# GNN layer pair (attention then three GIN layers): moving the start-up zeroing of the node padding and the table-zero source from GpSimd to Vector

A Trainium2 kernel in raw Bass, reviewed for correctness before it was run.

## The reference

~~~python
import numpy as np
import jax
import jax.numpy as jnp
def _softmax(x, axis=-1):
    return jax.nn.softmax(x, axis=axis)
def _gelu(x):
    return jax.nn.gelu(x, approximate=True)
def _silu(x):
    return jax.nn.silu(x)
def _sigmoid(x):
    return jax.nn.sigmoid(x)
def _layernorm(x, axis=-1, eps=1e-05):
    m = jnp.mean(x, axis=axis, keepdims=True)
    v = jnp.var(x, axis=axis, keepdims=True)
    return (x - m) / jnp.sqrt(v + eps)
def _scatter_add(tgt, idx, src, axis=0):
    return tgt.at[idx].add(src)
def _segment_sum(src, seg, n):
    return jax.ops.segment_sum(src, seg, n)
kernel_name = 'mk_gnn_preln_d2_gnn_r8_2fd842'
def setup_inputs(seed: int=0):
    np.random.seed(seed)
    _w = jnp.asarray
    def _rec_inputs():
        import jax
        import jax.numpy as jnp
        _gk = jax.random.key(seed)
        x = -0.000202 + 1 * jax.random.normal(jax.random.fold_in(_gk, 1), (6250, 128), jnp.float32)
        src = jax.random.randint(jax.random.fold_in(_gk, 2), (200000,), 0, 6250, jnp.int32)
        dst = jax.random.randint(jax.random.fold_in(_gk, 3), (200000,), 0, 6250, jnp.int32)
        _o = jnp.argsort(dst, stable=True)
        src = src[_o]
        dst = dst[_o]
        edge_attr_128 = -5.16925e-05 + 1.00005 * jax.random.normal(jax.random.fold_in(_gk, 12), (200000, 128), jnp.float32)
        edge_weight = jax.random.uniform(jax.random.fold_in(_gk, 14), (200000,), jnp.float32, 0.0, 1)
        return (x, src, dst, edge_attr_128, edge_weight)
    x, src, dst, edge_attr_128, edge_weight = _rec_inputs()
    def _L0_gnn_setup():
        import jax, jax.numpy as jnp
        import numpy as np
        N = 6250
        E = 200000
        D_IN = 128
        D_OUT = 128
        ALPHA = 0.2
        key = jax.random.key(seed)
        k1, k2, k3, k4, k5, k6 = jax.random.split(key, 6)
        stdv_w = 1.0 / np.sqrt(D_OUT)
        stdv_a = 1.0 / np.sqrt(2 * D_OUT)
        x = jax.random.normal(k1, (N, D_IN), dtype=jnp.float32)
        W = jax.random.uniform(k2, (D_IN, D_OUT), minval=-stdv_w, maxval=stdv_w, dtype=jnp.float32)
        a = jax.random.uniform(k3, (1, 2 * D_OUT), minval=-stdv_a, maxval=stdv_a, dtype=jnp.float32)
        adj_vals = jax.random.uniform(k4, (E,), dtype=jnp.float32)
        edge_index = jnp.stack([jax.random.randint(k5, (E,), 0, N, dtype=jnp.int32), jax.random.randint(k6, (E,), 0, N, dtype=jnp.int32)], axis=0)
        return {'x': x, 'W': W, 'a': a, 'adj_vals': adj_vals, 'edge_index': edge_index}
    _L0_gnn_all = _L0_gnn_setup()
    _L0_gnn_in = {k: v for k, v in _L0_gnn_all.items() if k in ('W', 'a')}
    del _L0_gnn_all
    def _L1_gnn_setup():
        import jax, jax.numpy as jnp
        import numpy as np
        N_NODES = 6250
        N_EDGES = 100000
        D = 128
        L = 3
        BN_EPS = 1e-05
        def _bn(h, gamma, beta):
            m = h.mean(axis=0)
            v = h.var(axis=0)
            return gamma * (h - m) * jax.lax.rsqrt(v + BN_EPS) + beta
        key = jax.random.key(seed)
        ks = jax.random.split(key, 12)
        x = jax.random.normal(ks[0], (N_NODES, D), dtype=jnp.float32)
        edge_index = jax.random.randint(ks[1], (2, N_EDGES), 0, N_NODES, dtype=jnp.int64)
        edge_attr = jax.random.normal(ks[2], (N_EDGES, D), dtype=jnp.float32)
        batch = jnp.zeros((N_NODES,), dtype=jnp.int64)
        s = 1.0 / np.sqrt(D)
        W1 = jax.random.uniform(ks[3], (L, D, D), jnp.float32, -s, s)
        b1 = jax.random.uniform(ks[4], (L, D), jnp.float32, -s, s)
        g_mlp = jnp.ones((L, D), jnp.float32)
        be_mlp = jnp.zeros((L, D), jnp.float32)
        W2 = jax.random.uniform(ks[5], (L, D, D), jnp.float32, -s, s)
        b2 = jax.random.uniform(ks[6], (L, D), jnp.float32, -s, s)
        g_out = jnp.ones((L, D), jnp.float32)
        be_out = jnp.zeros((L, D), jnp.float32)
        return {'x': x, 'edge_index': edge_index, 'edge_attr': edge_attr, 'batch': batch, 'W1': W1, 'b1': b1, 'g_mlp': g_mlp, 'be_mlp': be_mlp, 'W2': W2, 'b2': b2, 'g_out': g_out, 'be_out': be_out}
    _L1_gnn_all = _L1_gnn_setup()
    _L1_gnn_in = {k: v for k, v in _L1_gnn_all.items() if k in ('W1', 'b1', 'g_mlp', 'be_mlp', 'W2', 'b2', 'g_out', 'be_out')}
    del _L1_gnn_all
    return {'x': x, 'src': src, 'dst': dst, 'edge_attr_128': edge_attr_128, 'edge_weight': edge_weight, 'L0_gnn_W': _L0_gnn_in['W'], 'L0_gnn_a': _L0_gnn_in['a'], 'L1_gnn_W1': _L1_gnn_in['W1'], 'L1_gnn_b1': _L1_gnn_in['b1'], 'L1_gnn_g_mlp': _L1_gnn_in['g_mlp'], 'L1_gnn_be_mlp': _L1_gnn_in['be_mlp'], 'L1_gnn_W2': _L1_gnn_in['W2'], 'L1_gnn_b2': _L1_gnn_in['b2'], 'L1_gnn_g_out': _L1_gnn_in['g_out'], 'L1_gnn_be_out': _L1_gnn_in['be_out']}
def reference(x, src, dst, edge_attr_128, edge_weight, L0_gnn_W, L0_gnn_a, L1_gnn_W1, L1_gnn_b1, L1_gnn_g_mlp, L1_gnn_be_mlp, L1_gnn_W2, L1_gnn_b2, L1_gnn_g_out, L1_gnn_be_out):
    import jax
    import jax.numpy as jnp
    def _L0_gnn_ref(x, W, a, adj_vals, edge_index):
        import jax, jax.numpy as jnp
        import numpy as np
        N = 6250
        E = 200000
        D_IN = 128
        D_OUT = 128
        ALPHA = 0.2
        h = x @ W
        src = edge_index[0]
        dst = edge_index[1]
        a_src, a_dst = (a[0, :D_OUT], a[0, D_OUT:])
        score = h[src] @ a_src + h[dst] @ a_dst
        edge_e = jnp.exp(-jax.nn.leaky_relu(score, negative_slope=ALPHA)) * adj_vals
        e_rowsum = jax.ops.segment_sum(edge_e, src, num_segments=N)[:, None]
        h_prime = jax.ops.segment_sum(edge_e[:, None] * h[dst], src, num_segments=N)
        zero_row = e_rowsum == 0.0
        e_rowsum = jnp.where(zero_row, 1.0, e_rowsum)
        h_prime = jnp.where(zero_row, h, h_prime)
        h_prime = h_prime / e_rowsum
        return jax.nn.elu(h_prime)
    def _L1_gnn_ref(x, edge_index, edge_attr, batch, W1, b1, g_mlp, be_mlp, W2, b2, g_out, be_out):
        import jax, jax.numpy as jnp
        import numpy as np
        N_NODES = 6250
        N_EDGES = 100000
        D = 128
        L = 3
        BN_EPS = 1e-05
        def _bn(h, gamma, beta):
            m = h.mean(axis=0)
            v = h.var(axis=0)
            return gamma * (h - m) * jax.lax.rsqrt(v + BN_EPS) + beta
        src, dst = (edge_index[0], edge_index[1])
        for i in range(L):
            msg = jax.nn.relu(x[src] + edge_attr)
            aggr = jax.ops.segment_sum(msg, dst, num_segments=N_NODES)
            h = x + aggr
            h = h @ W1[i] + b1[i]
            h = jax.nn.relu(_bn(h, g_mlp[i], be_mlp[i]))
            h = h @ W2[i] + b2[i]
            h = _bn(h, g_out[i], be_out[i])
            if i != L - 1:
                h = jax.nn.relu(h)
            x = h
        return x
    edge_index = jnp.stack([src, dst])
    batch0 = jnp.zeros((6250,), jnp.int32)
    h = jnp.maximum(_layernorm(x, axis=-1), 0.0)
    x = x + _L0_gnn_ref(h, L0_gnn_W, L0_gnn_a, edge_weight, edge_index)
    h = jnp.maximum(_layernorm(x, axis=-1), 0.0)
    x = x + _L1_gnn_ref(h, edge_index, edge_attr_128, batch0, L1_gnn_W1, L1_gnn_b1, L1_gnn_g_mlp, L1_gnn_be_mlp, L1_gnn_W2, L1_gnn_b2, L1_gnn_g_out, L1_gnn_be_out)
    return x
_drawn_inputs = setup_inputs
def setup_inputs(seed=0):
    import zlib
    import numpy as np
    out = dict(_drawn_inputs(seed))
    spreads = {'L1_gnn_g_mlp': (1.0, 0.2),
     'L1_gnn_be_mlp': (0.0, 0.1),
     'L1_gnn_g_out': (1.0, 0.2),
     'L1_gnn_be_out': (0.0, 0.1)}
    factors = {'L0_gnn_a': 8.0, 'L1_gnn_b1': 8.0, 'L1_gnn_b2': 8.0}
    for name, (base, spread) in spreads.items():
        noise = np.random.default_rng([zlib.crc32(name.encode()), seed]).standard_normal(out[name].shape)
        drawn = base * np.exp(spread * noise) if base else spread * noise
        out[name] = jnp.asarray(drawn.astype(out[name].dtype))
    for name, factor in factors.items():
        out[name] = (out[name] * factor).astype(out[name].dtype)
    return out
~~~

## The kernel before

This version failed with a data race:

~~~text
RaceCondition: Serialization hazard (Pool instruction with Q7 core 0 writing SBUF partitions 96-111 then Pool instruction with Q7 core 6 writing SBUF partitions 96-111): the earlier instruction is Pool instruction #5 and engine Pool is only synchronized with Pool instructions through #4 when the current instruction issues; two Q7 cores both reading, or both writing, the same 16 SBUF partitions at the same time can corrupt data and hang the Pool engine (seen on trn2 hardware). Make the Pool engine wait for the earlier instruction's completion before it issues the current one.
Earlier instruction:
I-277 :  PL Memset out=[dt.float32@nodes_set+608256:[[6272, 32], [1, 128]]] mode=Const constant=0  update:S[nodes_padded]++1
Current instruction:
I-278 :  PL Memset out=[dt.float32@attr_set:[[2816, 128], [1, 1408]]] mode=Const constant=0  update:S[zeros_set]++1
~~~

~~~python
from contextlib import ExitStack
import concourse.bass as bass
from concourse import mybir
ALU = mybir.AluOpType
ACT = mybir.ActivationFunctionType
AX = mybir.AxisListType
F32 = mybir.dt.float32
I32 = mybir.dt.int32
RED = bass.bass_isa.ReduceOp
P = 128
D = 128
NODES = 6250
EDGES = 200000
LAYERS = 3
BLOCKS = -(-NODES // P)
LAST = NODES - (BLOCKS - 1) * P
COLS = BLOCKS * P
CHUNK = 512
CHUNKS = -(-COLS // CHUNK)
U = 11
GROUP = P * U
GROUPS = EDGES // GROUP
PAIRS = GROUPS // 2
TAIL = EDGES - GROUPS * GROUP
TAIL_AT = GROUPS * GROUP
ROW = 136
ONE, SCORE = D, D + 1
TABLES = 3
ACC_ROWS = 50 * P
ACC_CHUNK = 10
WINDOW = 128
MAX_WINDOWS = -(-NODES // WINDOW)
AGG_COLS = 50 * ROW
LN_EPS = 1e-05
BN_EPS = 1e-05
ALPHA = 0.2
assert GROUPS % 2 == 0 and 0 < TAIL < P and AGG_COLS >= NODES + WINDOW and ACC_ROWS >= NODES + P
def build(nc, x, src, dst, edge_attr, edge_weight, W, a, W1, b1, g_mlp, be_mlp, W2, b2, g_out, be_out, out):
    ctx = ExitStack()
    with ctx:
        def sb(name, shape, dt=F32):
            return ctx.enter_context(nc.sbuf_tensor(name, shape, dt))
        def sem(name):
            return ctx.enter_context(nc.semaphore(name))
        att_rows = nc.dram_tensor("att_rows", (COLS, ROW), F32).ap()
        gin_rows = [nc.dram_tensor(f"gin_rows{n}", (COLS, D), F32).ap() for n in range(LAYERS)]
        tables = [[nc.dram_tensor(f"sums_by_src{s}{j}", (ACC_ROWS, ROW), F32).ap() for j in range(TABLES)]
                  for s in range(2)]
        agg = sb("agg", [P, AGG_COLS])
        nodes = sb("nodes", [P, BLOCKS, D])
        work = sb("work", [P, AGG_COLS])
        att = sb("att", [P, BLOCKS, ROW])
        gath = sb("gath", [P, 2, U, ROW])
        attr = sb("attr", [P, 2, U, D])
        val = sb("val", [P, U, ROW])
        sent = sb("sent", [P, 2, U, ROW])
        srcb = sb("srcb", [P, 2, GROUP], I32)
        lo = sb("lo", [P, GROUP], I32)
        lo_hot = sb("lo_hot", [P, GROUP])
        match = sb("match", [P, U, P])
        masked = sb("masked", [P, U, P])
        hot = masked
        dst_rel = sb("dst_rel", [P, GROUPS + 1, U])
        dst_all = srcb[:, :, :].rearrange("p s e -> p (s e)")[:, 0:(GROUPS + 1) * U].rearrange("p (g k) -> p g k", k=U)
        src_i = sb("src_i", [P, 2, U], I32)
        dst_i = sb("dst_i", [P, 2, U], I32)
        wgt = sb("wgt", [P, 2, U])
        src_f = sb("src_f", [P, U])
        hi = sb("hi", [P, U], I32)
        hi_hot = sb("hi_hot", [P, U, BLOCKS])
        hi_prod = sb("hi_prod", [P, U, BLOCKS])
        rank = sb("rank", [P, U])
        to_own = sb("to_own", [P, U])
        moved = sb("moved", [P, U])
        sum_idx = sb("sum_idx", [P, 2, U], I32)
        s_src = sb("s_src", [P, U])
        z = sb("z", [P, U])
        zl = sb("zl", [P, U])
        ez = sb("ez", [P, U])
        e = sb("e", [P, U])
        s1 = sb("s1", [P, BLOCKS])
        stat = sb("stat", [P, 8, BLOCKS])
        ident = sb("ident", [P, P])
        lower = sb("lower", [P, P])
        iota_row = sb("iota_row", [P, P])
        iota_p = sb("iota_p", [P, 1])
        own_row = sb("own_row", [P, 1])
        shifts = sb("shifts", [P, MAX_WINDOWS + 1])
        dmax = sb("dmax", [P, GROUPS + 1])
        dneg = sb("dneg", [P, GROUPS + 1])
        gmax = sb("gmax", [P, GROUPS + 1])
        gneg = sb("gneg", [P, GROUPS + 1])
        win_f = sb("win_f", [1, 4, GROUPS + 1])
        base_i = sb("base_i", [1, GROUPS + 1], I32)
        span_i = sb("span_i", [1, GROUPS + 1], I32)
        count_i = sb("count_i", [1, GROUPS + 1], I32)
        first_i = sb("first_i", [1, GROUPS + 1], I32)
        W_sb = sb("W_sb", [P, D])
        a_sb = sb("a_sb", [P, 2 * D])
        W1_sb = sb("W1_sb", [P, LAYERS, D])
        W2_sb = sb("W2_sb", [P, LAYERS, D])
        par = sb("par", [P, 6, LAYERS])
        bn = sb("bn", [P, CHUNKS, 6])
        bn_mv = sb("bn_mv", [P, 2])
        bn_t = sb("bn_t", [P, 6])
        ps = ctx.enter_context(nc.psum_tensor("ps", [P, 8, CHUNK], F32))
        ps_score = ps[:, 0:2, :].rearrange("p b (k c) -> p (b k) c", c=64)
        PER = CHUNK // ROW
        flat = work[:, :]
        s_nodes, s_dsts, s_small = sem("nodes_loaded"), sem("dsts_loaded"), sem("weights_loaded")
        s_const, s_pad, s_zero, s_zeroed = sem("constants"), sem("nodes_padded"), sem("zeros_set"), sem("tables_zeroed")
        s_step = sem("vector_step")
        s_att_row, s_gin_row = sem("att_rows_stored"), [sem(f"gin_rows_stored{n}") for n in range(LAYERS)]
        s_extent, s_extents = sem("extents_by_partition"), sem("extents_of_groups")
        s_windows = sem("windows_listed")
        s_var, s_std = sem("variance_ready"), sem("deviation_ready")
        s_normed = [sem(f"normed{n}") for n in range(2)]
        TURNS = ["att_in", "gin_in"] + [f"gin_out{n}" for n in range(LAYERS)]
        s_turned = {t: sem(f"turned_{t}") for t in TURNS}
        s_copied = {t: sem(f"turned_copied_{t}") for t in TURNS}
        s_h, s_h_kept, s_att_ready = sem("h_product"), sem("h_kept"), sem("att_ready")
        s_cols = [sem(f"edge_columns_loaded{s}") for s in range(2)]
        s_srcf, s_hi, s_lo, s_lohot = sem("src_f_ready"), sem("hi_ready"), sem("lo_ready"), sem("lo_hot_ready")
        s_match, s_masked, s_rank = sem("match_ready"), sem("masked_ready"), sem("rank_ready")
        s_own, s_moved, s_idx = sem("to_own_ready"), sem("moved_ready"), sem("sum_idx_ready")
        s_hihot, s_hisel, s_score, s_ssrc = sem("hi_hot_ready"), sem("hi_prod_ready"), sem("scores_by_block"), sem("s_src_ready")
        s_z, s_zl, s_ez, s_e = sem("z_ready"), sem("leaky_ready"), sem("exp_ready"), sem("e_ready")
        s_val = [sem(f"val_ready{s}") for s in range(2)]
        s_sums, s_sent = sem("equal_sources_summed"), [sem(f"sent_ready{s}") for s in range(2)]
        s_gath = [sem(f"att_gathered{s}") for s in range(2)]
        s_added = [[sem(f"added_to_table{s}{j}") for j in range(TABLES)] for s in range(2)]
        s_table, s_tabled = sem("table_loaded"), sem("table_summed")
        s_min, s_expm = sem("elu_min_ready"), sem("elu_exp_ready")
        s_resid = sem("residual_ready")
        s_g = [[sem(f"gathered{n}{s}") for s in range(2)] for n in range(LAYERS)]
        s_idxs = [[sem(f"src_loaded{n}{s}") for s in range(2)] for n in range(LAYERS)]
        s_attr = [[sem(f"attr_loaded{n}{s}") for s in range(2)] for n in range(LAYERS)]
        s_raw = [[sem(f"message_summed{n}{s}") for s in range(2)] for n in range(LAYERS)]
        s_msg = [[sem(f"message_ready{n}{s}") for s in range(2)] for n in range(LAYERS)]
        s_free = [[sem(f"message_used{n}{s}") for s in range(2)] for n in range(LAYERS)]
        s_hot = [sem(f"hot_ready{n}") for n in range(LAYERS)]
        s_win = [sem(f"window_summed{n}") for n in range(LAYERS)]
        s_agg = [sem(f"window_added{n}") for n in range(LAYERS)]
        s_mm = [[sem(f"product{n}{m}") for m in range(2)] for n in range(LAYERS)]
        s_mmk = [[sem(f"product_kept{n}{m}") for m in range(2)] for n in range(LAYERS)]
        s_bnv = [[sem(f"bn_var{n}{m}") for m in range(2)] for n in range(LAYERS)]
        s_bns = [[sem(f"bn_std{n}{m}") for m in range(2)] for n in range(LAYERS)]
        s_bnp = [[sem(f"bn_scale{n}{m}") for m in range(2)] for n in range(LAYERS)]
        s_act = [[sem(f"normed_kept{n}{m}") for m in range(2)] for n in range(LAYERS)]
        s_out = sem("out_stored")
        s_pool = sem("pool_may_go")
        block = ctx.enter_context(nc.Block())
        def column(i, n, u=U):
            return n
        def edges(ap, i, slot):
            return ap[bass.ds((2 * i + slot) * GROUP, GROUP)]
        def adds_of(j, u=U):
            return len(range(j, u, TABLES))
        def by_block(t):
            return t.rearrange("p (b d) -> p b d", d=D)
        def width(c):
            return min(CHUNK, NODES - c * CHUNK)
        def blocks_of(c):
            return [(b, LAST if b == BLOCKS - 1 else P) for b in range(4 * c, min(4 * c + 4, BLOCKS))]
        @block.sync
        def _(sp):
            sp.wait_ge(s_pad, 1)
            whole = (BLOCKS - 1) * P
            sp.dma_start(nodes[:, 0:BLOCKS - 1, :], x[0:whole].rearrange("(b p) d -> p b d", p=P)).then_inc(s_nodes, 16)
            sp.dma_start(nodes[0:LAST, BLOCKS - 1, :], x[whole:NODES]).then_inc(s_nodes, 16)
            sp.dma_start(W_sb[:, :], W).then_inc(s_small, 16)
            sp.dma_start(a_sb[:, :], a[0].partition_broadcast(P)).then_inc(s_small, 16)
            sp.dma_start(W1_sb[:, :, :], W1.rearrange("l d n -> d l n")).then_inc(s_small, 16)
            sp.dma_start(W2_sb[:, :, :], W2.rearrange("l d n -> d l n")).then_inc(s_small, 16)
            with nc.allow_non_contiguous_dma(reason="six small parameters by feature"):
                for n, t in enumerate((b1, g_mlp, be_mlp, b2, g_out, be_out)):
                    sp.dma_start(par[:, n, :], t.rearrange("l d -> d l")).then_inc(s_small, 16)
            sp.dma_start(dst_all[:, 0:GROUPS, :], dst[0:TAIL_AT].rearrange("(g p k) -> p g k", p=P, k=U)).then_inc(s_dsts, 16)
            sp.dma_start(dst_all[0:TAIL, GROUPS, 0:1], dst[TAIL_AT:EDGES].rearrange("(p k) -> p k", k=1)).then_inc(s_dsts, 16)
            sp.wait_ge(s_zero, 1)
            zeros = attr[:, 0, :, :].rearrange("p k d -> p (k d)")[:, 0:ACC_CHUNK * ROW]
            for t in tables[0] + tables[1]:
                v = t.rearrange("(p q r) c -> q p (r c)", p=P, r=ACC_CHUNK)
                for q in range(ACC_ROWS // P // ACC_CHUNK):
                    sp.dma_start(v[q], zeros).then_inc(s_zeroed, 16)
            sp.wait_ge(s_att_ready, 1)
            sp.dma_start(att_rows.rearrange("(b p) c -> p b c", p=P), att[:, :, :]).then_inc(s_att_row, 16)
            def load_columns(i, slot, p, u, part):
                sp.wait_ge(s_val[slot], i)
                for to, of in ((src_i, src), (dst_i, dst), (wgt, edge_weight)):
                    sp.dma_start(to[0:p, slot, 0:u], part(of).rearrange("(p k) -> p k", k=u)).then_inc(s_cols[slot], 16)
                sp.dma_start(srcb[:, slot, 0:p * u], part(src).partition_broadcast(P)).then_inc(s_cols[slot], 16)
            with sp.Fori(0, PAIRS) as i:
                for slot in range(2):
                    load_columns(i, slot, P, U, lambda of: edges(of, i, slot))
            load_columns(PAIRS, 0, TAIL, 1, lambda of: of[TAIL_AT:EDGES])
            for s in range(2):
                for j in range(TABLES):
                    sp.wait_ge(s_added[s][j], 16 * (adds_of(j) * PAIRS + (1 if s == 0 and j == 0 else 0)))
            for n, t in enumerate(tables[0] + tables[1]):
                if n >= 2:
                    sp.wait_ge(s_tabled, n - 1)
                else:
                    sp.wait_ge(s_h_kept, CHUNKS)
                to = agg if n == 0 else work
                sp.dma_start(to[:, 0:BLOCKS * ROW].rearrange("p (b c) -> p b c", c=ROW),
                             t[0:COLS].rearrange("(b p) c -> p b c", p=P)).then_inc(s_table, 16)
            sp.wait_ge(s_normed[1], 1)
            sp.dma_start(gin_rows[0].rearrange("(b p) d -> p b d", p=P), by_block(flat[:, 0:COLS])).then_inc(s_gin_row[0], 16)
            for n in range(LAYERS):
                def load_group(i, slot, p, u, part, part_attr):
                    sp.wait_ge(s_raw[n][slot], i)
                    sp.dma_start(src_i[0:p, slot, 0:u], part(src).rearrange("(p k) -> p k", k=u)).then_inc(s_idxs[n][slot], 16)
                    sp.dma_start(attr[0:p, slot, 0:u, :], part_attr.rearrange("(p k) d -> p k d", k=u)).then_inc(s_attr[n][slot], 16)
                with sp.Fori(0, PAIRS) as i:
                    for slot in range(2):
                        load_group(i, slot, P, U, lambda of: edges(of, i, slot),
                                   edge_attr[bass.ds((2 * i + slot) * GROUP, GROUP), :])
                load_group(PAIRS, 0, TAIL, 1, lambda of: of[TAIL_AT:EDGES], edge_attr[TAIL_AT:EDGES, :])
                sp.wait_ge(s_copied[f"gin_out{n}"], CHUNKS)
                to, done = (gin_rows[n + 1], s_gin_row[n + 1]) if n + 1 < LAYERS else (out, s_out)
                sp.dma_start(to[0:whole].rearrange("(b p) d -> p b d", p=P),
                             by_block(flat[:, 0:whole])).then_inc(done, 16)
                sp.dma_start(to[whole:NODES], flat[0:LAST, whole:whole + D]).then_inc(done, 16)
            for n in range(LAYERS):
                sp.wait_ge(s_gin_row[n], 16 if n == 0 else 32)
            sp.wait_ge(s_out, 32)
        @block.gpsimd
        def _(pool):
            pool.memset(nodes[96:P, BLOCKS - 1, :], 0.0).then_inc(s_pad, 1)
            pool.memset(attr[:, 0, :, :], 0.0).then_inc(s_zero, 1)
            pool.memset(ident[:, :], 1.0).then_inc(s_const, 1)
            pool.memset(lower[:, :], 1.0).then_inc(s_const, 1)
            pool.wait_ge(s_const, 2)
            pool.affine_select(out=ident[:, :], in_=ident[:, :], compare_op=ALU.is_equal, fill=0.0,
                               base=0, pattern=[[-1, P]], channel_multiplier=1).then_inc(s_const, 1)
            pool.affine_select(out=lower[:, :], in_=lower[:, :], compare_op=ALU.is_gt, fill=0.0,
                               base=0, pattern=[[-1, P]], channel_multiplier=1).then_inc(s_const, 1)
            pool.iota(iota_row[:, :], [[1, P]], base=0, channel_multiplier=0,
                      allow_small_or_imprecise_dtypes=True).then_inc(s_const, 1)
            pool.iota(iota_p[:, :], [[1, 1]], base=0, channel_multiplier=1,
                      allow_small_or_imprecise_dtypes=True).then_inc(s_const, 1)
            pool.iota(own_row[:, :], [[1, 1]], base=NODES, channel_multiplier=1,
                      allow_small_or_imprecise_dtypes=True).then_inc(s_const, 1)
            pool.iota(shifts[:, :], [[WINDOW, MAX_WINDOWS + 1]], base=0, channel_multiplier=0,
                      allow_small_or_imprecise_dtypes=True).then_inc(s_const, 1)
            pool.wait_ge(s_extent, 1)
            pool.partition_all_reduce(gmax[:, :], dmax[:, :], P, RED.max).then_inc(s_extents, 1)
            pool.partition_all_reduce(gneg[:, :], dneg[:, :], P, RED.max).then_inc(s_extents, 1)
            def gather(i, slot, p, u):
                pool.wait_ge(s_cols[slot], 64 * (i + 1))
                pool.wait_ge(s_val[slot], i)
                pool.wait_ge(s_att_row, 16)
                pool.sem_inc(s_pool, 1)
                for k in range(u):
                    pool.indirect_dma_start(
                        out=gath[0:p, slot, k, :], out_offset=None, in_=att_rows,
                        in_offset=bass.IndirectOffsetOnAxis(ap=dst_i[0:p, slot, k:k + 1], axis=0),
                    ).then_inc(s_gath[slot], 16)
            def add_sums(i, slot, p, u):
                pool.wait_ge(s_sent[slot], 4 * (i + 1))
                pool.wait_ge(s_idx, 2 * i + slot + 1)
                for k in range(u):
                    j = k % TABLES
                    pool.wait_ge(s_added[slot][j], 16 * (adds_of(j) * i + k // TABLES))
                    pool.wait_ge(s_zeroed, 16 * 2 * TABLES * (ACC_ROWS // P // ACC_CHUNK))
                    pool.sem_inc(s_pool, 1)
                    pool.indirect_dma_start(
                        out=tables[slot][j],
                        out_offset=bass.IndirectOffsetOnAxis(ap=sum_idx[0:p, slot, k:k + 1], axis=0),
                        in_=sent[0:p, slot, k, :], in_offset=None, compute_op=ALU.add,
                    ).then_inc(s_added[slot][j], 16)
            gather(0, 0, P, U)
            with pool.Fori(0, PAIRS - 1) as i:
                gather(i, 1, P, U)
                add_sums(i, 0, P, U)
                gather(i + 1, 0, P, U)
                add_sums(i, 1, P, U)
            gather(PAIRS - 1, 1, P, U)
            add_sums(PAIRS - 1, 0, P, U)
            gather(PAIRS, 0, TAIL, 1)
            add_sums(PAIRS - 1, 1, P, U)
            add_sums(PAIRS, 0, TAIL, 1)
            for n in range(LAYERS):
                def gather_group(i, slot, p, u):
                    pool.wait_ge(s_idxs[n][slot], 16 * (i + 1))
                    pool.wait_ge(s_free[n][slot], i)
                    pool.wait_ge(s_gin_row[n], 16 if n == 0 else 32)
                    pool.sem_inc(s_pool, 1)
                    for k in range(u):
                        pool.indirect_dma_start(
                            out=gath[0:p, slot, k, 0:D], out_offset=None, in_=gin_rows[n],
                            in_offset=bass.IndirectOffsetOnAxis(ap=src_i[0:p, slot, k:k + 1], axis=0),
                        ).then_inc(s_g[n][slot], 16)
                with pool.Fori(0, PAIRS) as i:
                    for slot in range(2):
                        gather_group(i, slot, P, U)
                gather_group(PAIRS, 0, TAIL, 1)
        @block.scalar
        def _(act):
            def copy_turned(name, to):
                for c in range(CHUNKS):
                    act.wait_ge(s_turned[name], c + 1)
                    bank = 6 + c % 2
                    n = width(c)
                    act.activation(to[:, c * CHUNK:c * CHUNK + n], ps[:, bank, 0:n], ACT.Copy).then_inc(s_copied[name], 1)
            act.wait_ge(s_var, 1)
            act.activation(stat[:, 4, :], stat[:, 3, :], ACT.Sqrt).then_inc(s_std, 1)
            act.wait_ge(s_normed[0], 1)
            copy_turned("att_in", agg)
            for c in range(CHUNKS):
                act.wait_ge(s_h, c + 1)
                nb = len(blocks_of(c))
                act.activation(att[:, 4 * c:4 * c + nb, 0:D],
                               ps[:, 4 + c % 2, 0:nb * D].rearrange("p (b d) -> p b d", d=D), ACT.Copy).then_inc(s_h_kept, 1)
            def attend(i, slot, p, u):
                act.wait_ge(s_zl, 2 * i + slot + 1)
                act.activation(ez[0:p, 0:u], zl[0:p, 0:u], ACT.Exp, scale=-1.0).then_inc(s_ez, 1)
                act.wait_ge(s_sums, 2 * i + slot + 1)
                for j in range(TABLES):
                    act.wait_ge(s_added[slot][j], 16 * adds_of(j) * i)
                for b in range(4):
                    lo_k, hi_k = PER * b, min(PER * b + PER, U)
                    act.activation(sent[0:p, slot, lo_k:hi_k, :] if u == U else sent[0:p, slot, 0:1, b * 34:b * 34 + 34],
                                   (ps[0:p, 2 + b, 0:(hi_k - lo_k) * ROW] if u == U else ps[0:p, 2, b * 34:b * 34 + 34])
                                   .rearrange("p (k c) -> p k c", c=ROW if u == U else 34), ACT.Copy).then_inc(s_sent[slot], 1)
            with act.Fori(0, PAIRS) as i:
                for slot in range(2):
                    attend(i, slot, P, U)
            attend(PAIRS, 0, TAIL, 1)
            act.wait_ge(s_min, 1)
            act.activation(flat[:, 0:COLS], flat[:, 0:COLS], ACT.Exp).then_inc(s_expm, 1)
            act.wait_ge(s_var, 2)
            act.activation(stat[:, 4, :], stat[:, 3, :], ACT.Sqrt).then_inc(s_std, 1)
            act.wait_ge(s_normed[1], 1)
            copy_turned("gin_in", agg)
            for n in range(LAYERS):
                def messages(i, slot, p, u):
                    act.wait_ge(s_raw[n][slot], i + 1)
                    act.activation(gath[0:p, slot, 0:u, 0:D], gath[0:p, slot, 0:u, 0:D], ACT.Relu).then_inc(s_msg[n][slot], 1)
                with act.Fori(0, PAIRS) as i:
                    for slot in range(2):
                        messages(i, slot, P, U)
                messages(PAIRS, 0, TAIL, 1)
                for m in range(2):
                    to = flat if m == 0 else agg
                    for c in range(CHUNKS):
                        w = width(c)
                        act.wait_ge(s_mm[n][m], c + 1)
                        act.activation(to[:, c * CHUNK:c * CHUNK + w], ps[:, 4 + c % 2, 0:w], ACT.Identity,
                                       bias=par[:, 3 * m, n:n + 1]).then_inc(s_mmk[n][m], 1)
                    act.wait_ge(s_bnv[n][m], 1)
                    act.activation(bn_t[:, 1:2], bn_t[:, 0:1], ACT.Sqrt).then_inc(s_bns[n][m], 1)
                    act.wait_ge(s_bnp[n][m], 1)
                    for c in range(CHUNKS):
                        w = width(c)
                        act.activation(to[:, c * CHUNK:c * CHUNK + w], to[:, c * CHUNK:c * CHUNK + w],
                                       ACT.Identity if m == 1 and n == LAYERS - 1 else ACT.Relu,
                                       bias=bn_t[:, 5:6], scale=bn_t[:, 3:4]).then_inc(s_act[n][m], 1)
        @block.vector
        def _(vec):
            steps = [0]
            def link(ins):
                steps[0] += 1
                ins.then_inc(s_step, 1)
                vec.wait_ge(s_step, steps[0])
            def spread(t, n):
                return t.unsqueeze(2).to_broadcast([P, BLOCKS, n])
            def norm(n):
                h3 = by_block(flat[:, 0:COLS])
                sq = by_block(agg[:, 0:COLS])
                link(vec.tensor_reduce(stat[:, 0, :], nodes[:, :, :], AX.X, ALU.add))
                link(vec.tensor_scalar(stat[:, 1, :], stat[:, 0, :], 1.0 / D, None, ALU.mult))
                link(vec.tensor_tensor(h3, nodes[:, :, :], spread(stat[:, 1, :], D), ALU.subtract))
                link(vec.tensor_tensor(sq, h3, h3, ALU.mult))
                link(vec.tensor_reduce(stat[:, 2, :], sq, AX.X, ALU.add))
                vec.tensor_scalar(stat[:, 3, :], stat[:, 2, :], 1.0 / D, LN_EPS, ALU.mult, ALU.add).then_inc(s_var, 1)
                vec.wait_ge(s_std, n + 1)
                link(vec.reciprocal(stat[:, 5, :], stat[:, 4, :]))
                vec.scalar_tensor_tensor(h3, h3, 0.0, spread(stat[:, 5, :], D), ALU.max, ALU.mult).then_inc(s_normed[n], 1)
            vec.memset(dmax[:, :], 0.0)
            vec.memset(dneg[:, :], -float(NODES))
            vec.memset(att[:, :, ONE:ROW], 0.0)
            link(vec.memset(dst_rel[:, :, :], 0.0))
            link(vec.memset(att[:, :, ONE:ONE + 1], 1.0))
            vec.wait_ge(s_dsts, 32)
            vec.tensor_copy(dst_rel[:, 0:GROUPS, :], dst_all[:, 0:GROUPS, :])
            link(vec.tensor_copy(dst_rel[0:TAIL, GROUPS, 0:1], dst_all[0:TAIL, GROUPS, 0:1]))
            vec.tensor_reduce(dmax[:, 0:GROUPS], dst_rel[:, 0:GROUPS, :], AX.X, ALU.max)
            vec.tensor_copy(dmax[0:TAIL, GROUPS:GROUPS + 1], dst_rel[0:TAIL, GROUPS, 0:1])
            link(vec.tensor_reduce(dneg[:, 0:GROUPS], dst_rel[:, 0:GROUPS, :], AX.X, ALU.min))
            vec.tensor_scalar(dneg[:, 0:GROUPS], dneg[:, 0:GROUPS], -1.0, None, ALU.mult)
            vec.tensor_scalar(dneg[0:TAIL, GROUPS:GROUPS + 1], dst_rel[0:TAIL, GROUPS, 0:1], -1.0, None,
                              ALU.mult).then_inc(s_extent, 1)
            vec.wait_ge(s_nodes, 32)
            norm(0)
            vec.wait_ge(s_extents, 2)
            link(vec.tensor_tensor(dst_rel[:, :, :], dst_rel[:, :, :],
                                   gneg[:, :].unsqueeze(2).to_broadcast([P, GROUPS + 1, U]), ALU.add))
            vec.tensor_scalar(base_i[:, :], gneg[0:1, :], -1.0, None, ALU.mult)
            link(vec.tensor_tensor(span_i[:, :], gmax[0:1, :], gneg[0:1, :], ALU.add))
            link(vec.tensor_scalar(span_i[:, :], span_i[:, :], WINDOW.bit_length() - 1, None, ALU.logical_shift_right))
            link(vec.tensor_scalar(win_f[:, 0, :], span_i[:, :], 1.0, None, ALU.add))
            vec.tensor_copy(count_i[:, :], win_f[:, 0, :])
            link(vec.memset(win_f[:, 1, :], 0.0))
            link(vec.tensor_tensor_scan(win_f[:, 2, :], win_f[:, 0, :], win_f[:, 1, :], 0.0, ALU.add, ALU.add))
            vec.tensor_tensor(first_i[:, :], win_f[:, 2, :], win_f[:, 0, :], ALU.subtract).then_inc(s_windows, 1)
            vec.wait_ge(s_small, 160)
            vec.wait_ge(s_h_kept, CHUNKS)
            prod = by_block(flat[:, 0:COLS])
            vec.wait_ge(s_copied["att_in"], CHUNKS)
            h3 = att[:, :, 0:D]
            link(vec.tensor_tensor(prod, h3, a_sb[:, 0:D].unsqueeze(1).to_broadcast([P, BLOCKS, D]), ALU.mult))
            link(vec.tensor_reduce(s1[:, :], prod, AX.X, ALU.add))
            link(vec.tensor_tensor(prod, h3, a_sb[:, D:2 * D].unsqueeze(1).to_broadcast([P, BLOCKS, D]), ALU.mult))
            vec.tensor_reduce(att[:, :, SCORE], prod, AX.X, ALU.add).then_inc(s_att_ready, 1)
            vec.wait_ge(s_const, 8)
            def attend(i, slot, p, u):
                g = 2 * i + slot
                vec.wait_ge(s_cols[slot], 64 * (i + 1))
                src_row = srcb[:, slot, 0:p * u]
                src_kj = src_row.rearrange("p (j k) -> p k j", k=u)
                vec.tensor_copy(src_f[0:p, 0:u], src_i[0:p, slot, 0:u]).then_inc(s_srcf, 1)
                vec.tensor_scalar(hi[0:p, 0:u], src_i[0:p, slot, 0:u], 7, None, ALU.logical_shift_right).then_inc(s_hi, 1)
                vec.tensor_scalar(lo[:, 0:p * u], src_row, P - 1, None, ALU.bitwise_and).then_inc(s_lo, 1)
                vec.wait_ge(s_score, g)
                vec.wait_ge(s_lo, g + 1)
                vec.tensor_scalar(lo_hot[:, 0:p * u], lo[:, 0:p * u], iota_p[:, 0:1], None, ALU.is_equal).then_inc(s_lohot, 1)
                vec.wait_ge(s_sums, g)
                vec.wait_ge(s_srcf, g + 1)
                vec.tensor_tensor(match[0:p, 0:u, 0:p], src_kj[0:p], src_f[0:p, 0:u].unsqueeze(2).to_broadcast([p, u, p]),
                                  ALU.is_equal).then_inc(s_match, 1)
                vec.wait_ge(s_match, g + 1)
                vec.tensor_tensor(masked[0:p, 0:u, 0:p], match[0:p, 0:u, 0:p],
                                  lower[0:p, 0:p].unsqueeze(1).to_broadcast([p, u, p]), ALU.mult).then_inc(s_masked, 1)
                vec.wait_ge(s_masked, g + 1)
                vec.tensor_reduce(rank[0:p, 0:u], masked[0:p, 0:u, 0:p], AX.X, ALU.add).then_inc(s_rank, 1)
                vec.tensor_scalar(to_own[0:p, 0:u], src_f[0:p, 0:u], -1.0, own_row[0:p, 0:1], ALU.mult, ALU.add).then_inc(s_own, 1)
                vec.wait_ge(s_rank, g + 1)
                vec.wait_ge(s_own, g + 1)
                vec.scalar_tensor_tensor(moved[0:p, 0:u], rank[0:p, 0:u], 1.0, to_own[0:p, 0:u], ALU.min, ALU.mult).then_inc(s_moved, 1)
                vec.wait_ge(s_moved, g + 1)
                for j in range(TABLES):
                    vec.wait_ge(s_added[slot][j], 16 * adds_of(j) * i)
                vec.tensor_tensor(sum_idx[0:p, slot, 0:u], moved[0:p, 0:u], src_f[0:p, 0:u], ALU.add).then_inc(s_idx, 1)
                vec.wait_ge(s_hi, g + 1)
                vec.tensor_tensor(hi_hot[0:p, 0:u, :], iota_row[0:p, 0:BLOCKS].unsqueeze(1).to_broadcast([p, u, BLOCKS]),
                                  hi[0:p, 0:u].unsqueeze(2).to_broadcast([p, u, BLOCKS]), ALU.is_equal).then_inc(s_hihot, 1)
                vec.wait_ge(s_hihot, g + 1)
                vec.wait_ge(s_score, g + 1)
                vec.tensor_tensor(hi_prod[0:p, 0:u, :], hi_hot[0:p, 0:u, :], ps_score[0:p, 0:u, 0:BLOCKS], ALU.mult).then_inc(s_hisel, 1)
                vec.wait_ge(s_hisel, g + 1)
                vec.tensor_reduce(s_src[0:p, 0:u], hi_prod[0:p, 0:u, :], AX.X, ALU.add).then_inc(s_ssrc, 1)
                vec.wait_ge(s_ssrc, g + 1)
                vec.wait_ge(s_gath[slot], 16 * (U * i + u))
                vec.tensor_tensor(z[0:p, 0:u], s_src[0:p, 0:u], gath[0:p, slot, 0:u, SCORE], ALU.add).then_inc(s_z, 1)
                vec.wait_ge(s_z, g + 1)
                vec.scalar_tensor_tensor(zl[0:p, 0:u], z[0:p, 0:u], ALPHA, z[0:p, 0:u], ALU.mult, ALU.max).then_inc(s_zl, 1)
                vec.wait_ge(s_ez, g + 1)
                vec.tensor_tensor(e[0:p, 0:u], ez[0:p, 0:u], wgt[0:p, slot, 0:u], ALU.mult).then_inc(s_e, 1)
                vec.wait_ge(s_e, g + 1)
                vec.tensor_tensor(val[0:p, 0:u, :], gath[0:p, slot, 0:u, :],
                                  e[0:p, 0:u].unsqueeze(2).to_broadcast([p, u, ROW]), ALU.mult).then_inc(s_val[slot], 1)
            with vec.Fori(0, PAIRS) as i:
                for slot in range(2):
                    attend(i, slot, P, U)
            attend(PAIRS, 0, TAIL, 1)
            sums = agg[:, 0:BLOCKS * ROW]
            for t in range(1, 2 * TABLES):
                vec.wait_ge(s_table, 16 * (t + 1))
                vec.tensor_tensor(sums, sums, work[:, 0:BLOCKS * ROW], ALU.add).then_inc(s_tabled, 1)
                vec.wait_ge(s_tabled, t)
            s3 = sums.rearrange("p (b c) -> p b c", c=ROW)
            w3 = by_block(flat[:, 0:COLS])
            link(vec.tensor_scalar(stat[:, 0, :], s3[:, :, ONE], 0.0, None, ALU.is_equal))
            vec.tensor_scalar(stat[:, 2, :], stat[:, 0, :], -1.0, 1.0, ALU.mult, ALU.add)
            link(vec.tensor_tensor(stat[:, 1, :], s3[:, :, ONE], stat[:, 0, :], ALU.add))
            link(vec.reciprocal(stat[:, 3, :], stat[:, 1, :]))
            link(vec.tensor_tensor(s3[:, :, 0:D], s3[:, :, 0:D], spread(stat[:, 2, :], D), ALU.mult))
            link(vec.tensor_tensor(w3, att[:, :, 0:D], spread(stat[:, 0, :], D), ALU.mult))
            link(vec.tensor_tensor(s3[:, :, 0:D], s3[:, :, 0:D], w3, ALU.add))
            link(vec.tensor_tensor(s3[:, :, 0:D], s3[:, :, 0:D], spread(stat[:, 3, :], D), ALU.mult))
            vec.tensor_scalar(w3, s3[:, :, 0:D], 0.0, None, ALU.min).then_inc(s_min, 1)
            vec.scalar_tensor_tensor(nodes[:, :, :], s3[:, :, 0:D], 0.0, nodes[:, :, :], ALU.max, ALU.add).then_inc(s_resid, 1)
            vec.wait_ge(s_expm, 1)
            vec.wait_ge(s_resid, 1)
            link(vec.scalar_tensor_tensor(nodes[:, :, :], w3, -1.0, nodes[:, :, :], ALU.add, ALU.add))
            norm(1)
            for n in range(LAYERS):
                vec.wait_ge(s_copied["gin_in"] if n == 0 else s_act[n - 1][1], CHUNKS)
                def group(i, slot, p, u, base, first, count, rel):
                    vec.wait_ge(s_g[n][slot], 16 * (U * i + u))
                    vec.wait_ge(s_attr[n][slot], 16 * (i + 1))
                    vec.tensor_tensor(gath[0:p, slot, 0:u, 0:D], gath[0:p, slot, 0:u, 0:D], attr[0:p, slot, 0:u, :],
                                      ALU.add).then_inc(s_raw[n][slot], 1)
                    with vec.Fori(0, count) as w:
                        vec.scalar_tensor_tensor(
                            hot[0:p, 0:u, :], rel.unsqueeze(2).to_broadcast([p, u, WINDOW]), shifts[0:p, bass.ds(w, 1)],
                            iota_row[0:p, 0:WINDOW].unsqueeze(1).to_broadcast([p, u, WINDOW]),
                            ALU.subtract, ALU.is_equal).then_inc(s_hot[n], 1)
                        vec.wait_ge(s_win[n], first + w + 1)
                        vec.wait_ge(s_agg[n], first + w)
                        part = agg[:, bass.ds(nc.s_assert_within(base + w * WINDOW, 0, NODES - 1, skip_runtime_bounds_check_because="a window begins at a destination or before one"), WINDOW)]
                        vec.tensor_tensor(part, part, ps[:, 0, 0:WINDOW], ALU.add).then_inc(s_agg[n], 1)
                    vec.sem_inc(s_free[n][slot], 1)
                def listed(t, g, most):
                    return vec.value_load(t[0:1, g], min_val=0, max_val=most)
                vec.wait_ge(s_windows, 1)
                with vec.Fori(0, PAIRS) as i:
                    for slot in range(2):
                        at = bass.ds(2 * i + slot, 1)
                        group(i, slot, P, U, listed(base_i, at, NODES - 1), listed(first_i, at, GROUPS * MAX_WINDOWS),
                              listed(count_i, at, MAX_WINDOWS), dst_rel[:, at, :].rearrange("p a k -> p (a k)"))
                at = slice(GROUPS, GROUPS + 1)
                group(PAIRS, 0, TAIL, 1, listed(base_i, at, NODES - 1), listed(first_i, at, GROUPS * MAX_WINDOWS),
                      listed(count_i, at, MAX_WINDOWS), dst_rel[0:TAIL, GROUPS, 0:1])
                for m in range(2):
                    to = flat if m == 0 else agg
                    for c in range(CHUNKS):
                        w = width(c)
                        vec.wait_ge(s_mmk[n][m], c + 1)
                        ins = vec.bn_stats(bn[:, c, :], to[:, c * CHUNK:c * CHUNK + w])
                    link(ins)
                    link(vec.bn_aggr(bn_mv[:, :], bn[:, :, :].rearrange("p c s -> p (c s)")))
                    vec.tensor_scalar(bn_t[:, 0:1], bn_mv[:, 1:2], BN_EPS, None, ALU.add).then_inc(s_bnv[n][m], 1)
                    vec.wait_ge(s_bns[n][m], 1)
                    link(vec.reciprocal(bn_t[:, 2:3], bn_t[:, 1:2]))
                    link(vec.tensor_tensor(bn_t[:, 3:4], bn_t[:, 2:3], par[:, 3 * m + 1, n:n + 1], ALU.mult))
                    link(vec.tensor_tensor(bn_t[:, 4:5], bn_mv[:, 0:1], bn_t[:, 3:4], ALU.mult))
                    vec.tensor_tensor(bn_t[:, 5:6], par[:, 3 * m + 2, n:n + 1], bn_t[:, 4:5], ALU.subtract).then_inc(s_bnp[n][m], 1)
                name = f"gin_out{n}"
                for c in range(CHUNKS):
                    vec.wait_ge(s_turned[name], c + 1)
                    for b, size in blocks_of(c):
                        to = flat[0:size, b * D:(b + 1) * D]
                        of = ps[0:size, 6 + c % 2, (b % 4) * D:(b % 4 + 1) * D]
                        if n == LAYERS - 1:
                            ins = vec.tensor_tensor(to, of, nodes[0:size, b, :], ALU.add)
                        else:
                            ins = vec.tensor_copy(to, of)
                    ins.then_inc(s_copied[name], 1)
        @block.tensor
        def _(pe):
            def turn(name, of):
                for c in range(CHUNKS):
                    if c >= 2:
                        pe.wait_ge(s_copied[name], c - 1)
                    for b, size in blocks_of(c):
                        ins = of(b, size, ps[:, 6 + c % 2, (b % 4) * P:(b % 4 + 1) * P])
                    ins.then_inc(s_turned[name], 1)
            def to_features(b, size, to):
                return pe.transpose(to[:, 0:P], flat[:, b * D:(b + 1) * D], ident[:, :])
            def to_nodes(b, size, to):
                return pe.transpose(to[0:size, :], agg[:, b * P:b * P + size], ident[:, :])
            pe.wait_ge(s_const, 3)
            pe.wait_ge(s_normed[0], 1)
            turn("att_in", to_features)
            pe.wait_ge(s_small, 160)
            for c in range(CHUNKS):
                pe.wait_ge(s_copied["att_in"], c + 1)
                if c >= 2:
                    pe.wait_ge(s_h_kept, c - 1)
                for b, size in blocks_of(c):
                    ins = pe.matmul(ps[:, 4 + c % 2, (b % 4) * D:(b % 4 + 1) * D], agg[:, b * P:(b + 1) * P], W_sb[:, :],
                                    start=True, stop=True)
                ins.then_inc(s_h, 1)
            pe.wait_ge(s_att_ready, 1)
            pe.wait_ge(s_h_kept, CHUNKS)
            def attend(i, slot, p, u):
                g = 2 * i + slot
                pe.wait_ge(s_lohot, g + 1)
                pe.wait_ge(s_hisel, g)
                hot_kj = lo_hot[:, 0:p * u].rearrange("p (j k) -> p k j", k=u)
                for k in range(u):
                    ins = pe.matmul(ps_score[0:p, k, 0:BLOCKS], hot_kj[:, k, :], s1[:, :], start=True, stop=True)
                ins.then_inc(s_score, 1)
                pe.wait_ge(s_val[slot], i + 1)
                pe.wait_ge(s_match, g + 1)
                pe.wait_ge(s_sent[0], 4 * (i + slot))
                pe.wait_ge(s_sent[1], 4 * i)
                for k in range(u):
                    at = (k % PER) * ROW
                    ins = pe.matmul(ps[0:p, 2 + k // PER, at:at + ROW], match[0:p, k, 0:p], val[0:p, k, :], start=True, stop=True)
                ins.then_inc(s_sums, 1)
            with pe.Fori(0, PAIRS) as i:
                for slot in range(2):
                    attend(i, slot, P, U)
            attend(PAIRS, 0, TAIL, 1)
            pe.wait_ge(s_normed[1], 1)
            turn("gin_in", to_features)
            for n in range(LAYERS):
                def group(i, slot, p, u, first, count):
                    with pe.Fori(0, count) as w:
                        pe.wait_ge(s_msg[n][slot], i + 1)
                        pe.wait_ge(s_hot[n], first + w + 1)
                        pe.wait_ge(s_agg[n], first + w)
                        for k in range(u):
                            ins = pe.matmul(ps[:, 0, 0:WINDOW], gath[0:p, slot, k, 0:D], hot[0:p, k, :],
                                            start=(k == 0), stop=(k == u - 1))
                        ins.then_inc(s_win[n], 1)
                def listed(t, g, most):
                    return pe.value_load(t[0:1, g], min_val=0, max_val=most)
                pe.wait_ge(s_windows, 1)
                with pe.Fori(0, PAIRS) as i:
                    for slot in range(2):
                        at = bass.ds(2 * i + slot, 1)
                        group(i, slot, P, U, listed(first_i, at, GROUPS * MAX_WINDOWS), listed(count_i, at, MAX_WINDOWS))
                at = slice(GROUPS, GROUPS + 1)
                group(PAIRS, 0, TAIL, 1, listed(first_i, at, GROUPS * MAX_WINDOWS), listed(count_i, at, MAX_WINDOWS))
                pe.wait_ge(s_free[n][0], PAIRS + 1)
                last = listed(first_i, at, GROUPS * MAX_WINDOWS) + listed(count_i, at, MAX_WINDOWS)
                pe.wait_ge(s_agg[n], last)
                if n > 0:
                    pe.wait_ge(s_gin_row[n], 32)
                else:
                    pe.wait_ge(s_gin_row[0], 16)
                for m in range(2):
                    of, w_sb = (agg, W1_sb) if m == 0 else (flat, W2_sb)
                    for c in range(CHUNKS):
                        w = width(c)
                        if m == 1:
                            pe.wait_ge(s_act[n][0], c + 1)
                        if c >= 2:
                            pe.wait_ge(s_mmk[n][m], c - 1)
                        pe.matmul(ps[:, 4 + c % 2, 0:w], w_sb[:, n, :], of[:, c * CHUNK:c * CHUNK + w],
                                  start=True, stop=True).then_inc(s_mm[n][m], 1)
                pe.wait_ge(s_act[n][1], CHUNKS)
                turn(f"gin_out{n}", to_nodes)
_INS = ["x", "src", "dst", "edge_attr_128", "edge_weight", "L0_gnn_W", "L0_gnn_a", "L1_gnn_W1", "L1_gnn_b1",
        "L1_gnn_g_mlp", "L1_gnn_be_mlp", "L1_gnn_W2", "L1_gnn_b2", "L1_gnn_g_out", "L1_gnn_be_out"]
def kernel(**inputs):
    import numpy as _np
    import concourse.bacc as _bacc
    from concourse import mybir as _mybir
    from concourse.bass_utils import run_bass_kernel_spmd as _run
    nc = _bacc.Bacc("TRN2", target_bir_lowering=False, num_devices=1)
    arrays, args = {}, []
    for name in _INS:
        t = _np.ascontiguousarray(inputs[name])
        arrays[f"in_{name}"] = t
        args.append(nc.dram_tensor(f"in_{name}", t.shape, _mybir.dt.from_np(t.dtype), kind="ExternalInput").ap())
    args.append(nc.dram_tensor("out_nodes", (NODES, D), F32, kind="ExternalOutput").ap())
    build(nc, *args)
    r = _run(nc, [arrays], core_ids=[0])
    return r.results[0]["out_nodes"]
~~~

## The change

The kernel runs a pre-norm graph-attention layer and a three-layer GIN with batch norm. Edge rows are gathered, and attention sums are accumulated in DRAM, by indirect DMA. This revision issues the two start-up memsets, of the node padding rows and of the `attr` buffer that supplies zeros for the tables, on Vector. The memsets, selects and iotas that GpSimd then runs are all whole-height and start at partition 0, so in them each Q7 core keeps to its own 16 partitions.

~~~diff
--- before.py
+++ after.py
@@ -226,10 +226,8 @@
                 sp.wait_ge(s_gin_row[n], 16 if n == 0 else 32)
             sp.wait_ge(s_out, 32)
         @block.gpsimd
         def _(pool):
-            pool.memset(nodes[96:P, BLOCKS - 1, :], 0.0).then_inc(s_pad, 1)
-            pool.memset(attr[:, 0, :, :], 0.0).then_inc(s_zero, 1)
             pool.memset(ident[:, :], 1.0).then_inc(s_const, 1)
             pool.memset(lower[:, :], 1.0).then_inc(s_const, 1)
             pool.wait_ge(s_const, 2)
             pool.affine_select(out=ident[:, :], in_=ident[:, :], compare_op=ALU.is_equal, fill=0.0,
@@ -377,8 +375,10 @@
                 vec.tensor_scalar(stat[:, 3, :], stat[:, 2, :], 1.0 / D, LN_EPS, ALU.mult, ALU.add).then_inc(s_var, 1)
                 vec.wait_ge(s_std, n + 1)
                 link(vec.reciprocal(stat[:, 5, :], stat[:, 4, :]))
                 vec.scalar_tensor_tensor(h3, h3, 0.0, spread(stat[:, 5, :], D), ALU.max, ALU.mult).then_inc(s_normed[n], 1)
+            vec.memset(nodes[96:P, BLOCKS - 1, :], 0.0).then_inc(s_pad, 1)
+            vec.memset(attr[:, 0, :, :], 0.0).then_inc(s_zero, 1)
             vec.memset(dmax[:, :], 0.0)
             vec.memset(dneg[:, :], -float(NODES))
             vec.memset(att[:, :, ONE:ROW], 0.0)
             link(vec.memset(dst_rel[:, :, :], 0.0))
~~~

## The check

The check is the build for the chip, then a run in the instruction-level simulator with its race detector on. The run must end, and the outputs must be finite and agree with the reference within bounds. The ways it can end:

A. it passes
B. a data race: two accesses to the same memory (SBUF, PSUM or DRAM) that nothing orders, a PSUM bank conflict among them
C. a semaphore race: a wait that different increments can meet, or an increment or clear that is not ordered with a wait and can change what the wait sees
D. deadlock or hang: instructions wait on each other for ever, whether the build finds the cycle, the simulator stops, or the run times out
E. NaN or inf turns up in an output or on the way
F. wrong values: finite, but they differ from the reference by more than the check allows
G. a read of memory that was never written or still holds another tile's data, or an access out of bounds
H. the build refuses the kernel: no space, an operand or instruction that the hardware rules do not allow, or a check of the builder such as low-precision accumulation
I. the chip stops the program with an error

## The review, before the run

**The reported hazard.** The `nodes[96:P, ...]` memset put Q7 core 0 on partitions 96-111, and the full-height memset behind it put core 6 there. The Pool memsets, selects and iotas left (`ident`, `lower`, two `affine_select`, four `iota`) all span 128 partitions from 0, so core k keeps partitions 16k to 16k+15. `pool.wait_ge(s_const, 2)` covers the read-after-write on `ident` and `lower`.

**`nodes` padding.** LAST = 6250 - 48*128 = 106, so the memset covers rows 96-127 and the second x load rewrites 96-105. `sp.wait_ge(s_pad, 1)` precedes both loads. `norm(0)` follows `vec.wait_ge(s_nodes, 32)`, which orders the memset transitively. Both memsets precede every Vector wait, so SP cannot be starved.

**`attr` as zeros.** `sp.wait_ge(s_zero, 1)` orders the memset before the 30 stores. Each store reads 1360 of 1408 columns. Pool waits `s_zeroed` for 16*6*5 = 480 before any accumulate. SP waits on `s_added` before layer 0 reloads `attr`, so the zero reads have ended.

**`s_const`.** There are eight increments: two memsets, two selects, four iotas. PE waits 3 for `ident`, relying on in-order completion. The Trainium skill (GPSIMD Engine Reference) says an instruction completes only when all eight cores have finished, so the third increment belongs to the `ident` select.

**Remaining Pool work.** `partition_all_reduce` follows the iotas with only `s_extent`, which proves nothing about earlier Pool work. This is the place that deserves the least trust: it is safe if the reduction is modelled with native partitions per core. The first indirect DMA waits `s_att_row`, which follows `vec.wait_ge(s_extents, 2)`, so both reductions are complete by then.

**Attention counts.** GROUPS = 142, PAIRS = 71, TAIL = 64. `s_cols` rises 64 per trip, and its reload waits `s_val[slot] >= i`. Gathers add 16*11 per trip and the tail waits 16*(11*71+1). `adds_of` gives 4, 4, 3. Each accumulate waits for all earlier adds to its table, so no two overlap. Pool order is gather(i,1), add(i,0), gather(i+1,0), add(i,1); each wait is met by work already issued, so no cycle forms.

**Unique scatter rows.** `lower` keeps j < p, so a repeated source moves to row NODES+p, below 6400. Rows 6250-6271 do reach the loaded tables, but only as finite padding that no gather index or BN width covers.

**PSUM.** Scores use banks 0-1 and are gated by `s_hisel`. Sums use banks 2-5, at most three 136-wide rows each, gated by `s_sent`. Products alternate banks 4 and 5 behind `s_h_kept` or `s_mmk`; turns alternate banks 6 and 7 behind `s_copied`. GIN windows use bank 0, with `s_agg` before each rewrite. Every column read was written.

**GIN windows.** Counts and prefix sums agree between PE and Vector through `first_i` and `count_i`. `hot` is rewritten only after `s_win`. `s_free` is raised after Vector saw PE finish, so `gath` is safe to reload. The largest window ends at 6249+128 = 6377, inside the 6664 columns of `agg` written by the table load.

**Buffer reuse.** `srcb` as `dst_all` is consumed before `s_att_ready`. `agg` takes table 0 only after `s_h_kept`. In the GIN layers `flat` is overwritten by ACT only after PE has seen `s_gin_row`.

**Same-engine Vector hazards.** Dependent operations use `link` or their own semaphore. `dmax` and `dneg` are separated from their memsets by links.

**Numerics.** ELU, leaky ReLU, zero rows, layer norm and BN affine match the reference in fp32. Padding rows have zero variance in `norm(0)`, but eps keeps the reciprocal finite. `agg` columns 6250-6271 hold squares from `norm(0)`, so they are initialised.

**Build.** The earlier version built and reached the simulator. A Vector fp32 memset over 32 partitions from 96 adds no input operand and no space.

Chances: A 79%, B 10%, C 2%, D 3%, E 1%, F 2%, G 1%, H 1%, I 1%.

Forecast: A

## The result

The version passed the check.

## Why

The earlier run decides the main point. The tool named as the earlier instruction Pool instruction #5, the memset of `nodes[96:P, BLOCKS - 1, :]`, with Q7 core 0 writing partitions 96-111. The next memset, of `attr[:, 0, :, :]`, put core 6 on the same partitions with no wait between. Both memsets now run on Vector. The memsets, selects and iotas left on Pool all start at partition 0 and cover 128 partitions, so each core keeps its own 16. The same check now passes.

**The `nodes` padding.** LAST is 106, so the memset of rows 96-127 and the second x load both write rows 96-105. `sp.wait_ge(s_pad, 1)` stands before both loads, and the increment is on the memset itself. `norm(0)` then follows `vec.wait_ge(s_nodes, 32)`. Without the SP wait, zeros and x data would race on ten rows.

**Where the memsets stand on Vector.** SP reaches `sp.wait_ge(s_pad, 1)` before it issues the two dst loads that bring `s_dsts` to 32. The memsets stand above `vec.wait_ge(s_dsts, 32)`. Placed below that wait, the `nodes` memset would deadlock the kernel: SP would wait for a memset behind a Vector wait that only SP's later loads can meet (not run).

**The zero source.** `sp.wait_ge(s_zero, 1)` orders the memset before 6 * 5 = 30 stores, which read 1360 of 1408 columns. Pool waits for 480 on `s_zeroed` before it accumulates. SP waits on all of `s_added` before layer 0 reloads `attr`, so the stores have read it by then.

**Pool order after the change.** `s_pad` used to come from Pool, so `s_extent` carried an indirect proof that the first Pool memset had finished. It now proves nothing about Pool, though it never covered the memsets, selects and iotas that stay there. `partition_all_reduce` follows the iotas behind `pool.wait_ge(s_extent, 1)` alone, and the race detector accepted this.

**Accumulation into the tables.** `adds_of` is 4, 4 and 3, and each add waits for `16 * (adds_of(j) * i + k // TABLES)`. No two adds to one table are in flight together. Within one add the rows are distinct, because a repeated source moves to `NODES + p`. Without the wait, additions could be lost. Every row of a repeated source already holds the full sum from the `match` product, so the move keeps that sum from being sent to one row more than once.

**GIN windows.** `vec.sem_inc(s_free[n][slot], 1)` follows the wait on `s_win`, so it frees `gath` safely. It does not prove that the last addition into `agg` has landed. `pe.wait_ge(s_agg[n], last)` proves that, before PE reads `agg` for the first product. The window columns end at 6377, inside the 6664 that the table load wrote.

**What is open.** The earlier run stopped at the first hazard, so beyond a build that went through it says nothing about the rest of the kernel; only the present pass does. The margin by which the values agree is not shown. A Pool wait between the two memsets instead of the move was not run. Why the detector accepts the reductions, by its model of their partitions or otherwise, is not shown.

## On a chip

The two `partition_all_reduce` calls stand behind the iotas and behind each other with no wait on earlier Pool work, and nothing shown says which partitions each core touches in them. The Trainium skill, GPSIMD Engine Reference, states that consecutive Pool instructions do not act as a barrier between cores and that stale reads were measured on trn2, so this stretch is not shown to be safe on a chip. No run on a chip is shown.

## The review in hindsight

The forecast was right. The deciding step was the first paragraph: it read the tool's core-to-partition mapping, saw that the offset memset made core 0 work on core 6's partitions, and checked that the memsets, selects and iotas left on Pool span all 128 partitions from 0. The placement check, "Both memsets precede every Vector wait, so SP cannot be starved", ruled out a deadlock that the move could have brought.

Two steps were thinner than they look. For `s_const` it relied on in-order completion and argued for it from an instruction completing only when all eight cores have finished. That alone does not order two instructions; the further step is that each core takes its instructions in order, so no later instruction can complete first.

For `partition_all_reduce` it rightly said that `s_extent` proves nothing about earlier Pool work, but left the place open.

## What to carry to other kernels

When a GpSimd instruction starts at a partition other than 0, work out which core touches which 16 partitions and compare with its neighbours; the failed run shows that program order does not separate two cores. Moving the instruction to another engine removes that clash between cores, but then follow its semaphore again and look for accesses of the same bytes that the old engine's order had covered. Check that it still stands above every wait that depends on it, and list which waits had been ordering the old engine through it.
